# Degree row sums moved from the second attention pass into the encoder gaps, with one chunk left in pass 1

A Trainium2 kernel in raw Bass, reviewed for correctness before it was run.

## The reference

~~~python
import numpy as np
import jax
import jax.numpy as jnp
def _softmax(x, axis=-1):
    return jax.nn.softmax(x, axis=axis)
def _gelu(x):
    return jax.nn.gelu(x, approximate=True)
def _silu(x):
    return jax.nn.silu(x)
def _sigmoid(x):
    return jax.nn.sigmoid(x)
def _layernorm(x, axis=-1, eps=1e-05):
    m = jnp.mean(x, axis=axis, keepdims=True)
    v = jnp.var(x, axis=axis, keepdims=True)
    return (x - m) / jnp.sqrt(v + eps)
def _scatter_add(tgt, idx, src, axis=0):
    return tgt.at[idx].add(src)
def _segment_sum(src, seg, n):
    return jax.ops.segment_sum(src, seg, n)
kernel_name = 'mk_adj_resnorm_d4_adj_r2_817e0f'
def setup_inputs(seed: int=0):
    np.random.seed(seed)
    _w = jnp.asarray
    def _rec_inputs():
        import jax
        import jax.numpy as jnp
        _gk = jax.random.key(seed)
        x = -0.001003 + 1 * jax.random.normal(jax.random.fold_in(_gk, 1), (2048, 256), jnp.float32)
        _w = (1.0 + jnp.arange(2048, dtype=jnp.float32)) ** (-0.5)
        _w = _w / _w.mean()
        _pij = jnp.clip(0.0078125 * _w[:, None] * _w[None, :], 0.0, 1.0)
        _a = jax.random.uniform(jax.random.fold_in(_gk, 2), (2048, 2048)) < _pij
        _a = jnp.logical_or(_a, jnp.eye(2048, dtype=bool))
        _af = _a.astype(jnp.float32)
        adj = _af
        return (x, adj)
    x, adj = _rec_inputs()
    def _L0_gnn_setup():
        import jax, jax.numpy as jnp
        import numpy as np
        N, F, H = (1536, 256, 4)
        D = F // H
        ALPHA = 0.5
        EPS = 1e-06
        def _batchnorm(x, gamma, beta):
            m = jnp.mean(x, axis=0)
            v = jnp.var(x, axis=0)
            return (x - m) * jax.lax.rsqrt(v + EPS) * gamma + beta
        def _masked_softmax(scores, mask):
            s = jnp.where(mask, scores, -jnp.inf)
            att = jax.nn.softmax(s, axis=-1)
            return jnp.where(mask, att, 0.0)
        def _mlp_block(x, Wm, bm, g, b):
            h = jax.nn.elu(x @ Wm.T + bm) + x
            return _batchnorm(h, g, b)
        key = jax.random.key(seed)
        ks = jax.random.split(key, 12)
        X = jax.random.normal(ks[0], (N, F), dtype=jnp.float32)
        eye = jnp.eye(N, dtype=jnp.float32)
        local = (jax.random.uniform(ks[1], (N, N)) < 32.0 / N).astype(jnp.float32)
        local = jnp.clip(local + eye, 0.0, 1.0)
        longr = (jax.random.uniform(ks[2], (N, N)) < 16.0 / N).astype(jnp.float32)
        longr = jnp.clip(longr + eye, 0.0, 1.0)
        W = jax.random.normal(ks[3], (H, D, D), dtype=jnp.float32) * 0.1
        V = jax.random.normal(ks[4], (H, 2, D, 1), dtype=jnp.float32) * 0.1
        return {'X': X, 'local_pattern': local, 'long_range_pattern': longr, 'W': W, 'V': V, 'enc_bn_gamma': jnp.ones((F,), jnp.float32), 'enc_bn_beta': jnp.zeros((F,), jnp.float32), 'enc_mlp_W': jax.random.normal(ks[5], (F, F), dtype=jnp.float32) * 0.02, 'enc_mlp_b': jnp.zeros((F,), jnp.float32), 'enc_mlp_bn_gamma': jnp.ones((F,), jnp.float32), 'enc_mlp_bn_beta': jnp.zeros((F,), jnp.float32), 'dec_mlp_W': jax.random.normal(ks[6], (F, F), dtype=jnp.float32) * 0.02, 'dec_mlp_b': jnp.zeros((F,), jnp.float32), 'dec_mlp_bn_gamma': jnp.ones((F,), jnp.float32), 'dec_mlp_bn_beta': jnp.zeros((F,), jnp.float32)}
    _L0_gnn_all = _L0_gnn_setup()
    _L0_gnn_in = {k: v for k, v in _L0_gnn_all.items() if k in ('W', 'V', 'enc_bn_gamma', 'enc_bn_beta', 'enc_mlp_W', 'enc_mlp_b', 'enc_mlp_bn_gamma', 'enc_mlp_bn_beta', 'dec_mlp_W', 'dec_mlp_b', 'dec_mlp_bn_gamma', 'dec_mlp_bn_beta')}
    del _L0_gnn_all
    def _L1_gnn_setup():
        import jax, jax.numpy as jnp
        import numpy as np
        N = 4096
        DIN = 256
        DOUT = 256
        key = jax.random.key(seed)
        k1, k2, k3 = jax.random.split(key, 3)
        H_in = jax.random.normal(k1, (N, DIN), dtype=jnp.float32)
        u = jax.random.uniform(k2, (N, N), dtype=jnp.float32)
        upper = (u < 0.005).astype(jnp.float32)
        upper = jnp.triu(upper, k=1)
        A = upper + upper.T
        limit = np.sqrt(6.0 / (DIN + DOUT)).astype(np.float32)
        W = jax.random.uniform(k3, (DIN, DOUT), dtype=jnp.float32, minval=-limit, maxval=limit)
        return {'H_in': H_in, 'A': A, 'W': W}
    _L1_gnn_all = _L1_gnn_setup()
    _L1_gnn_in = {k: v for k, v in _L1_gnn_all.items() if k in ('W',)}
    del _L1_gnn_all
    def _L2_gnn_setup():
        import jax, jax.numpy as jnp
        import numpy as np
        N = 4096
        DIM_IN = 256
        DIM_Q = 256
        DIM_K = 256
        key = jax.random.key(seed)
        ks = jax.random.split(key, 9)
        s = 0.02
        return {'x': jax.random.normal(ks[0], (N, DIM_IN), dtype=jnp.float32), 'adj_matrix': jax.random.normal(ks[1], (N, N), dtype=jnp.float32), 'spatial_matrix': jax.random.normal(ks[2], (N, N), dtype=jnp.float32), 'Wq': jax.random.normal(ks[3], (DIM_IN, DIM_Q), dtype=jnp.float32) * s, 'bq': jax.random.normal(ks[4], (DIM_Q,), dtype=jnp.float32) * s, 'Wk': jax.random.normal(ks[5], (DIM_IN, DIM_K), dtype=jnp.float32) * s, 'bk': jax.random.normal(ks[6], (DIM_K,), dtype=jnp.float32) * s, 'Wv': jax.random.normal(ks[7], (DIM_IN, DIM_K), dtype=jnp.float32) * s, 'bv': jax.random.normal(ks[8], (DIM_K,), dtype=jnp.float32) * s}
    _L2_gnn_all = _L2_gnn_setup()
    _L2_gnn_in = {k: v for k, v in _L2_gnn_all.items() if k in ('Wq', 'bq', 'Wk', 'bk', 'Wv', 'bv')}
    del _L2_gnn_all
    def _L3_gnn_setup():
        import jax, jax.numpy as jnp
        import numpy as np
        EPS = 1e-08
        key = jax.random.key(seed)
        k1, k2, k3, k4 = jax.random.split(key, 4)
        N, IN, OUT = (4096, 256, 256)
        x = jax.random.normal(k1, (N, IN), dtype=jnp.float32)
        adj = jax.random.uniform(k2, (N, N), dtype=jnp.float32)
        W = jax.random.normal(k3, (OUT, IN), dtype=jnp.float32) * (1.0 / np.sqrt(IN))
        b = jax.random.normal(k4, (OUT,), dtype=jnp.float32) * 0.01
        return {'x': x, 'adj': adj, 'W': W, 'b': b}
    _L3_gnn_all = _L3_gnn_setup()
    _L3_gnn_in = {k: v for k, v in _L3_gnn_all.items() if k in ('W', 'b')}
    del _L3_gnn_all
    return {'x': x, 'adj': adj, 'L0_gnn_W': _L0_gnn_in['W'], 'L0_gnn_V': _L0_gnn_in['V'], 'L0_gnn_enc_bn_gamma': _L0_gnn_in['enc_bn_gamma'], 'L0_gnn_enc_bn_beta': _L0_gnn_in['enc_bn_beta'], 'L0_gnn_enc_mlp_W': _L0_gnn_in['enc_mlp_W'], 'L0_gnn_enc_mlp_b': _L0_gnn_in['enc_mlp_b'], 'L0_gnn_enc_mlp_bn_gamma': _L0_gnn_in['enc_mlp_bn_gamma'], 'L0_gnn_enc_mlp_bn_beta': _L0_gnn_in['enc_mlp_bn_beta'], 'L0_gnn_dec_mlp_W': _L0_gnn_in['dec_mlp_W'], 'L0_gnn_dec_mlp_b': _L0_gnn_in['dec_mlp_b'], 'L0_gnn_dec_mlp_bn_gamma': _L0_gnn_in['dec_mlp_bn_gamma'], 'L0_gnn_dec_mlp_bn_beta': _L0_gnn_in['dec_mlp_bn_beta'], 'L1_gnn_W': _L1_gnn_in['W'], 'L2_gnn_Wq': _L2_gnn_in['Wq'], 'L2_gnn_bq': _L2_gnn_in['bq'], 'L2_gnn_Wk': _L2_gnn_in['Wk'], 'L2_gnn_bk': _L2_gnn_in['bk'], 'L2_gnn_Wv': _L2_gnn_in['Wv'], 'L2_gnn_bv': _L2_gnn_in['bv'], 'L3_gnn_W': _L3_gnn_in['W'], 'L3_gnn_b': _L3_gnn_in['b']}
def reference(x, adj, L0_gnn_W, L0_gnn_V, L0_gnn_enc_bn_gamma, L0_gnn_enc_bn_beta, L0_gnn_enc_mlp_W, L0_gnn_enc_mlp_b, L0_gnn_enc_mlp_bn_gamma, L0_gnn_enc_mlp_bn_beta, L0_gnn_dec_mlp_W, L0_gnn_dec_mlp_b, L0_gnn_dec_mlp_bn_gamma, L0_gnn_dec_mlp_bn_beta, L1_gnn_W, L2_gnn_Wq, L2_gnn_bq, L2_gnn_Wk, L2_gnn_bk, L2_gnn_Wv, L2_gnn_bv, L3_gnn_W, L3_gnn_b):
    import jax
    import jax.numpy as jnp
    def _L0_gnn_ref(X, local_pattern, long_range_pattern, W, V, enc_bn_gamma, enc_bn_beta, enc_mlp_W, enc_mlp_b, enc_mlp_bn_gamma, enc_mlp_bn_beta, dec_mlp_W, dec_mlp_b, dec_mlp_bn_gamma, dec_mlp_bn_beta):
        import jax, jax.numpy as jnp
        import numpy as np
        N, F, H = (1536, 256, 4)
        D = F // H
        ALPHA = 0.5
        EPS = 1e-06
        def _batchnorm(x, gamma, beta):
            m = jnp.mean(x, axis=0)
            v = jnp.var(x, axis=0)
            return (x - m) * jax.lax.rsqrt(v + EPS) * gamma + beta
        def _masked_softmax(scores, mask):
            s = jnp.where(mask, scores, -jnp.inf)
            att = jax.nn.softmax(s, axis=-1)
            return jnp.where(mask, att, 0.0)
        def _mlp_block(x, Wm, bm, g, b):
            h = jax.nn.elu(x @ Wm.T + bm) + x
            return _batchnorm(h, g, b)
        n = X.shape[0]
        Xh = X.reshape(n, H, D).transpose(1, 0, 2)
        Xw = jnp.einsum('hnd,hde->hne', Xh, W)
        f1 = jnp.einsum('hnd,hd->hn', Xw, V[:, 0, :, 0])
        f2 = jnp.einsum('hnd,hd->hn', Xw, V[:, 1, :, 0])
        sig = jax.nn.sigmoid(f1[:, :, None] + f2[:, None, :])
        lmask = (local_pattern != 0)[None]
        gmask = (long_range_pattern != 0)[None]
        local_att = _masked_softmax(local_pattern[None] * sig, lmask)
        long_att = _masked_softmax(long_range_pattern[None] * sig, gmask)
        att = ALPHA * long_att + (1.0 - ALPHA) * local_att
        Xa = jnp.einsum('hij,hjd->hid', att, Xw)
        Xc = Xa.transpose(1, 0, 2).reshape(n, F)
        Xn = _batchnorm(Xc, enc_bn_gamma, enc_bn_beta)
        emb = _mlp_block(Xn, enc_mlp_W, enc_mlp_b, enc_mlp_bn_gamma, enc_mlp_bn_beta)
        Yh = emb.reshape(n, H, D).transpose(1, 0, 2)
        Y = jnp.einsum('hij,hjd->hid', att, Yh)
        Y = jnp.einsum('hnd,hed->hne', Y, W)
        Yc = Y.transpose(1, 0, 2).reshape(n, F)
        Yc = jax.nn.elu(Yc)
        out = _mlp_block(Yc, dec_mlp_W, dec_mlp_b, dec_mlp_bn_gamma, dec_mlp_bn_beta)
        return out
    def _L1_gnn_ref(H_in, A, W):
        import jax, jax.numpy as jnp
        import numpy as np
        N = 4096
        DIN = 256
        DOUT = 256
        A_ = A + jnp.eye(A.shape[0], dtype=A.dtype)
        d_inv_sqrt = jax.lax.rsqrt(A_.sum(axis=1))
        A_norm = A_ * d_inv_sqrt[:, None] * d_inv_sqrt[None, :]
        H_out = jnp.matmul(jnp.matmul(A_norm, H_in), W)
        return jax.nn.relu(H_out)
    def _L2_gnn_ref(x, adj_matrix, spatial_matrix, Wq, bq, Wk, bk, Wv, bv):
        import jax, jax.numpy as jnp
        import numpy as np
        N = 4096
        DIM_IN = 256
        DIM_Q = 256
        DIM_K = 256
        query = x @ Wq + bq
        key = x @ Wk + bk
        value = x @ Wv + bv
        scale = 1.0 / jnp.sqrt(jnp.asarray(query.shape[-1], dtype=query.dtype))
        a = query @ key.T * scale
        a = a + adj_matrix + spatial_matrix
        attn = jax.nn.softmax(a, axis=-1)
        return attn @ value
    def _L3_gnn_ref(x, adj, W, b):
        import jax, jax.numpy as jnp
        import numpy as np
        EPS = 1e-08
        deg = adj.sum(axis=1)
        dis = (deg + EPS) ** (-0.5)
        a_norm = dis[:, None] * adj * dis[None, :]
        h = a_norm @ x
        return h @ W.T + b
    x = _layernorm(x + _L0_gnn_ref(x, adj, adj, L0_gnn_W, L0_gnn_V, L0_gnn_enc_bn_gamma, L0_gnn_enc_bn_beta, L0_gnn_enc_mlp_W, L0_gnn_enc_mlp_b, L0_gnn_enc_mlp_bn_gamma, L0_gnn_enc_mlp_bn_beta, L0_gnn_dec_mlp_W, L0_gnn_dec_mlp_b, L0_gnn_dec_mlp_bn_gamma, L0_gnn_dec_mlp_bn_beta), axis=-1)
    x = _layernorm(x + _L1_gnn_ref(x, adj, L1_gnn_W), axis=-1)
    x = _layernorm(x + _L2_gnn_ref(x, adj, adj, L2_gnn_Wq, L2_gnn_bq, L2_gnn_Wk, L2_gnn_bk, L2_gnn_Wv, L2_gnn_bv), axis=-1)
    x = _layernorm(x + _L3_gnn_ref(x, adj, L3_gnn_W, L3_gnn_b), axis=-1)
    return x
_drawn_inputs = setup_inputs
def setup_inputs(seed=0):
    import zlib
    import numpy as np
    out = dict(_drawn_inputs(seed))
    spreads = {'L0_gnn_enc_bn_gamma': (1.0, 0.2),
     'L0_gnn_enc_bn_beta': (0.0, 2.0),
     'L0_gnn_enc_mlp_b': (0.0, 0.8),
     'L0_gnn_enc_mlp_bn_gamma': (1.0, 0.2),
     'L0_gnn_enc_mlp_bn_beta': (0.0, 0.423),
     'L0_gnn_dec_mlp_b': (0.0, 0.706),
     'L0_gnn_dec_mlp_bn_gamma': (1.0, 0.2),
     'L0_gnn_dec_mlp_bn_beta': (0.0, 0.1)}
    factors = {'L2_gnn_Wq': 8.0, 'L2_gnn_bq': 8.0, 'L2_gnn_Wk': 8.0, 'L2_gnn_bk': 64.0, 'L3_gnn_b': 6.589}
    for name, (base, spread) in spreads.items():
        noise = np.random.default_rng([zlib.crc32(name.encode()), seed]).standard_normal(out[name].shape)
        drawn = base * np.exp(spread * noise) if base else spread * noise
        out[name] = jnp.asarray(drawn.astype(out[name].dtype))
    for name, factor in factors.items():
        out[name] = (out[name] * factor).astype(out[name].dtype)
    return out
~~~

## The kernel before

This version passed the check below.

Parts that the change does not touch are left out, as marked.

~~~python
from contextlib import ExitStack
import concourse.bass as bass
from concourse import mybir
ACT = mybir.ActivationFunctionType
ALU = mybir.AluOpType
AX = mybir.AxisListType
F32 = mybir.dt.float32
BF16 = mybir.dt.bfloat16
P = 128
N = 2048
F = 256
H = 4
D = F // H
NB = N // P
FB = F // P
CH = 512
NC = N // CH
BPC = CH // P
EPS_BN = 1e-6
EPS_LN = 1e-5
EPS_DEG = 1e-8
MOVING = 96
GB = BPC
NG = NB // GB
TINY = 1e-30
PER_BANK = 6
HEAD_BANKS = 3
W_ENC, W_DEC, W_L1, W_Q, W_K, W_V, W_L3 = range(7)
G_ENC, B_ENC, BIAS_ENC, G_ENC2, B_ENC2, BIAS_DEC, G_DEC, B_DEC, BIAS_Q, BIAS_K = range(10)
def gnn_stack(nc, x, xT, adjT, wbd, wtbd, v0rep, v1, weights, params, rows, out):
    with ExitStack() as ctx:
        def sb(name, shape, dt=F32):
            return ctx.enter_context(nc.sbuf_tensor(name, shape, dt))
        def sem(name):
            return ctx.enter_context(nc.semaphore(name))
# ... lines 36 to 85 left out
        feat_3 = node_b[:, :].rearrange("p (c n) -> p c n", c=FB)
        e_tmp = node_b[:, 0:2 * CH].rearrange("p (k n) -> p k n", k=2)
        r_tmp = node_b[:, 2 * CH:4 * CH].rearrange("p (k n) -> p k n", k=2)
        ax_chunk = node_b[:, 0:FB * CH].rearrange("p (c n) -> p c n", c=FB)
        nodes = node_a[:, :].rearrange("p (b f) -> p b f", b=NB)
        adj_row = node_a[:, :].rearrange("p (k n) -> p k n", k=2)
        f1 = f1_all[:, :].rearrange("p (h n) -> p h n", h=H)
        prob = f1_all[:, 0:2 * N].rearrange("p (k n) -> p k n", k=2)
        prob_t = f1_all[:, 2 * N:4 * N].rearrange("p (k b i) -> p k b i", k=2, b=NB)
        w_flat = w_all[:, :, :, :].rearrange("p w c f -> p (w c f)")
        def bf16_nodes(words):
            return words.bitcast(BF16).rearrange("p (b f) -> p b f", b=NB)
        half = NB * F // 2
        parts = [[bf16_nodes(big[:, s * half:(s + 1) * half]) for s in range(3)],
                 [bf16_nodes(big[:, 0:half]), bf16_nodes(big[:, half:2 * half]), bf16_nodes(w_flat[:, 0:half])]]
        rest = [nodes, w_flat[:, half:half + GB * F].rearrange("p (b f) -> p b f", b=GB)]
        adj_flat = adj_t[:, :, :].rearrange("p b i -> p (b i)")
        diagonal = [adj_flat[:, 0:(NB - 1) * (N + P)].rearrange("p (b i) -> p b i", i=N + P)[:, :, 0:P],
                    adj_flat[:, (NB - 1) * (N + P):].unsqueeze(1)]
        ps = ctx.enter_context(nc.psum_tensor("ps", [P, 8, CH], F32))
        in_x = sem("in_x")
        in_h = sem("in_h")
        in_w = sem("in_w")
        in_res = sem("in_res")
        adj_in = [sem("adj_in0"), sem("adj_in1")]
        adj_cast = sem("adj_cast")
        consts = sem("consts")
        const_a = sem("const_a")
        full = {}
        kept = {}
        for st in ("wv", "f1", "xw", "deg", "xcT", "enc", "emb", "yT", "yw", "dec", "l0",
                   "ax", "z", "x2T", "qk", "v"):
            full[st] = sem("full_" + st)
# ... lines 119 to 166 left out
        PAIR = 2 * NB
        PASS = 2 * PAIR
        block = ctx.enter_context(nc.Block())
        @block.sync
        def _(sp):
            sp.dma_start(wtbd_s[:], wtbd.rearrange("c p e -> p c e")).then_inc(in_h, 16)
            sp.dma_start(v0_s[:], v0rep.rearrange("h p e -> p h e")).then_inc(in_h, 16)
            for c in range(FB):
                sp.dma_start(x_t[:, c, :], xT[c * P:(c + 1) * P, :]).then_inc(in_x, 16)
            for s in range(2):
                sp.dma_start(adj_row[:, s, :], adjT[s * P:(s + 1) * P, :]).then_inc(adj_in[s], 16)
            with sp.Fori(1, NB // 2) as m:
                for s in range(2):
                    sp.wait_ge(adj_cast, 2 * m + s - 1)
                    sp.dma_start(adj_row[:, s, :], adjT[bass.ds((2 * m + s) * P, P), :]).then_inc(adj_in[s], 16)
            sp.wait_ge(att_free, 4 + PASS + 2)
            sp.dma_start(x_now[:], x.rearrange("(b p) f -> p b f", p=P)).then_inc(in_res, 16)
            out_v = out.rearrange("(b p) f -> p b f", p=P)
            with sp.Fori(0, NG) as g:
                sp.wait_ge(ln_done, g + (3 * NG + 1))
                sp.dma_start(out_v[:, bass.ds(g * GB, GB), :], x_now[:, bass.ds(g * GB, GB), :]).then_inc(out_done, 16)
            sp.wait_ge(out_done, 16 * NG)
        @block.gpsimd
        def _(pool):
            pool.memset(ident[:], 0.0).then_inc(const_a, 1)
            pool.memset(eye_b[:], 0.0).then_inc(const_a, 1)
            pool.memset(two_b[:], 0.0).then_inc(const_a, 1)
            pool.memset(zeros_b[:], 0.0).then_inc(consts, 1)
            pool.memset(ones_b[:], 1.0).then_inc(att_free, 4)
            pool.memset(mov_s[:, :, D:D + 1], 1.0).then_inc(consts, 1)
            pool.memset(mov_s[:, :, D + 1:MOVING], 0.0).then_inc(consts, 1)
# ... lines 198 to 215 left out
            def power(dst, src, width):
                nonlocal n
                n += 1
                pool.wait_ge(var_ready, n)
                pool.tensor_tensor(dst, src, minus_half[:, 0:width], ALU.pow).then_inc(rstd_ready, 1)
            def ln_power(ln, g, slot):
                pool.wait_ge(ln_var, g + (NG * ln + 1))
                pool.tensor_tensor(ln_rs[:, slot, :], ln_ve[:, slot, :], minus_half[:], ALU.pow).then_inc(ln_rstd, 1)
            moving(0, 0)
            moving(0, 1)
            power(bn_rs[:], bn_ve[:], FB)
            power(bn_rs[:], bn_ve[:], FB)
            pool.wait_ge(kept["emb"], 4)
            pool.wait_ge(emb_late, 4)
            moving(1, 0)
            moving(1, 1)
            for l, g in ((l, 2 * pair + t) for pair in range(2) for l in range(2) for t in range(2)):
                power(dinv[:, l, g, :], deg_ve[:, l, g, :], GB)
            power(bn_rs[:], bn_ve[:], FB)
            for g in range(NG):
                ln_power(0, g, g % 2)
            with pool.Fori(0, NG) as g:
                ln_power(1, g, 0)
            pool.wait_ge(kept["qk"], 8)
            for b in range(2):
                pool.tensor_copy(q_blk[:, b], feat_2[:, :, b * P:(b + 1) * P]).then_inc(q_ready, 1)
            def q_copies(g):
                for t in range(GB):
                    if isinstance(g, int) and g * GB + t + 2 >= NB:
                        continue
                    pool.wait_ge(s_full, GB * g + (t + 1))
                    pool.tensor_copy(q_blk[:, t % 2], feat_2[:, :, bass.ds((GB * g + (t + 2)) * P, P)]).then_inc(q_ready, 1)
            with pool.Fori(0, NG - 1) as g:
                q_copies(g)
# ... lines 250 to 255 left out
        def _(act):
            act.dma_start(v1_s[:], v1.rearrange("c p e -> p c e")).then_inc(in_h, 16)
            act.dma_start(wbd_x[:, :, 0:P], wbd.rearrange("c p e -> p c e")).then_inc(in_h, 16)
            def drain(st, dsts):
                for k, (dst, src) in enumerate(dsts):
                    act.wait_ge(full[st], k + 1)
                    act.activation(dst, src, ACT.Copy).then_inc(kept[st], 1)
            def head_dst(buf):
                return [(buf[:, c, i * CH:(i + 1) * CH], ps[:, c * NC + i, :]) for c in range(FB) for i in range(NC)]
            def keep_f1(h):
                for i in range(NC):
                    act.wait_ge(full["f1"], NC * h + i + 1)
                    act.activation(f1[:, h, i * CH:(i + 1) * CH], ps[:, NC * h + i, :], ACT.Copy).then_inc(kept["f1"], 1)
            keep_f1(0)
            def attention(ps_no, pair, between=None):
                g0 = PASS * ps_no + PAIR * pair
                def tanhs(m, k, free=False):
                    for t in (k, k + 1):
                        if g0 == 0 and isinstance(m, int) and k == 0:
# ... lines 275 to 282 left out
                        act.activation(att_tile(ps_no, pair, m, t), f1[:, h:h + 1, :], ACT.Tanh, scale=0.5,
                                       bias=f2_half[:, bass.ds(2 * m + k // 2, 1), h]).then_inc(tanh_done, 1)
                def expo(m, t):
                    act.wait_ge(tanh_done, 4 * m + (g0 + t + 1))
                    tile = att_tile(ps_no, pair, m, t)
                    act.activation(tile, tile, ACT.Exp, scale=0.5).then_inc(exp_done, 1)
                def two_tiles(m, k, free=False):
                    tanhs(m, k, free)
                    expo(m, k)
                    expo(m, k + 1)
                start = 0
                if g0 == 0:
                    two_tiles(0, 0)
                    two_tiles(0, 2)
                    start = 1
                if between is not None:
                    two_tiles(0, 0, free=True)
                    between[0]()
                    tanhs(0, 2, free=True)
                    expo(0, 2)
                    between[1]()
                    expo(0, 3)
                    two_tiles(1, 0, free=True)
                    two_tiles(1, 2)
                    start = 2
                with act.Fori(start, NB // 2) as m:
                    two_tiles(m, 0)
                    two_tiles(m, 2)
            attention(0, 0)
            act.wait_ge(full["f1"], H * NC)
            act.wait_ge(full["xw"], NB)
            act.dma_start(par[:], params).then_inc(in_w, 16)
            act.dma_start(w_all[:], weights).then_inc(in_w, 16)
            act.dma_start(row_s[:], rows).then_inc(in_w, 16)
            act.wait_ge(f1_late, 2 * NC)
            attention(0, 1)
            elu_n = 0
            def elu_parts(st, bias):
                nonlocal elu_n
                for k in range(8):
                    b = par[:, bias, k % FB:k % FB + 1] if bias is not None else 0.0
                    act.wait_ge(full[st], k + 1)
                    if elu_n >= 2:
                        act.wait_ge(elu_free, elu_n - 1)
                    act.activation(e_tmp[:, elu_n % 2, :], ps[:, k, :], ACT.Exp, bias=b).then_inc(elu_e, 1)
                    act.activation(r_tmp[:, elu_n % 2, :], ps[:, k, :], ACT.Relu, bias=b).then_inc(kept[st], 1)
                    elu_n += 1
            def encode():
                drain("xcT", head_dst(feat_1))
                act.wait_ge(in_w, 48)
                elu_parts("enc", BIAS_ENC)
                act.wait_ge(elu_done, 8)
            def late_emb():
                for k in range(4, 8):
                    act.wait_ge(full["emb"], k + 1)
                    act.activation(yh[:, 2 * k:2 * k + 2, :], ps[:, k, :].rearrange("p (b f) -> p b f", b=2), ACT.Copy)\
                        .then_inc(emb_late, 1)
            attention(1, 0, between=(encode, late_emb))
            attention(1, 1)
            drain("yT", head_dst(feat_1))
            elu_parts("yw", None)
            elu_parts("dec", BIAS_DEC)
            for t in range(NG + 2):
                if t < NG:
                    act.wait_ge(ln_shift_ready, t + 1)
                    for b in range(GB):
                        o = (b % 2) * F
                        ins = act.activation(x_now[:, GB * t + b, :], ps[:, 2 * t + b // 2, o:o + F], ACT.Identity,
                                             scale=ln_rs[:, t % 2, b:b + 1], bias=ln_shift[:, t % 2, b:b + 1])
                    ins.then_inc(ln_done, 1)
                for s in (1, 2, 0):
                    g = t - s
                    if 0 <= g < NG:
                        rows_g = slice(g * GB, (g + 1) * GB)
                        act.wait_ge(cut_rest[s], g + 1)
                        act.activation(parts[0][s][:, rows_g, :], rest[0][:, rows_g, :], ACT.Copy).then_inc(part_ready[s], 1)
            def drain_ax(layer):
                with act.Fori(0, NC) as m:
                    for c in range(FB):
                        act.wait_ge(full["ax"], FB * m + (8 * layer + c + 1))
                        if c == 0:
                            act.wait_ge(full["z"], 2 * m + (8 * layer + 2))
                        act.activation(ax_chunk[:, c, :], ps[:, c, :], ACT.Copy).then_inc(kept["ax"], 1)
            drain_ax(0)
            drain("x2T", [(feat_1[:, c, i * CH:(i + 1) * CH], ps[:, chunk_bank(i) + c, :])
                          for i in range(NC) for c in range(FB)])
            def softmax_exp(ib, b):
                act.wait_ge(max_ready, ib + 1)
                act.activation(prob[:, b, :], ps[:, 0:4, :], ACT.Exp, bias=neg_max[:, b:b + 1],
                               accum_out=row_sum[:, bass.ds(ib, 1)]).then_inc(p_ready, 1)
            def drains(ib, b):
                for q, bank in ((0, 4), (2, 6)):
                    act.wait_ge(t_full, 4 * ib + (q + 1))
                    act.activation(prob_t[:, b, q * BPC:(q + 1) * BPC, :],
                                   ps[:, bank, :].rearrange("p (k i) -> p k i", k=BPC),
                                   ACT.Copy).then_inc(t_act, 1)
            softmax_exp(0, 0)
            with act.Fori(0, NB // 2 - 1) as m:
# ... lines 381 to 389 left out
        def _(v):
            steps = 0
            def step(ins):
                nonlocal steps
                steps += 1
# ... lines 395 to 400 left out
            v.wait_ge(in_h, 64)
            v.tensor_copy(wv0_s[:], ps[:, 7, :].rearrange("p (h e) -> p h e", h=H)).then_inc(kept["wv"], 1)
            v.wait_ge(full["wv"], 2)
            v.tensor_copy(wbd_x[:, :, P:P + 2], ps[:, 6, 0:4].rearrange("p (c e) -> p c e", c=FB)).then_inc(kept["wv"], 1)
            for b in range(NB):
                v.wait_ge(full["xw"], b + 1)
                src = ps[:, xw_bank(b), 0:FB * (P + 2)].rearrange("p (c e) -> p c e", c=FB)
                v.tensor_scalar(f2_half[:, b, :].rearrange("p (c e) -> p c e", c=FB), src[:, :, P:P + 2], 0.5, None,
                                ALU.mult).then_inc(f2_kept, 1)
                v.tensor_copy(yh[:, b, :].rearrange("p (c e) -> p c e", c=FB), src[:, :, 0:P]).then_inc(kept["xw"], 1)
            def mask_tile(ps_no, pair, m, k):
                g0 = PASS * ps_no + PAIR * pair
                row = adj_t[:, bass.ds(2 * m + k // 2, 1), :]
                if g0 == 0 and k % 2 == 0:
                    v.wait_ge(adj_in[k // 2], 16 * m + 16)
                    v.tensor_copy(row, adj_row[:, k // 2:k // 2 + 1, :]).then_inc(adj_cast, 1)
                    v.wait_ge(adj_cast, 2 * m + (k // 2 + 1))
                v.wait_ge(exp_done, 4 * m + (g0 + k + 1))
                tile = att_tile(ps_no, pair, m, k)
                for o in (0, N // 2):
                    v.tensor_tensor(tile[:, :, o:o + N // 2], tile[:, :, o:o + N // 2], row[:, :, o:o + N // 2],
                                    ALU.mult).then_inc(mask_done, 1)
            def mask(ps_no, pair, first=0):
                first_way = ps_no == 0 and pair == 0
                peel = first or first_way or (ps_no and not pair)
                for k in range(first, 4 if peel else 0):
                    mask_tile(ps_no, pair, 0, k)
                    if first_way:
                        for n in (2 * k, 2 * k + 1):
                            v.wait_ge(full["f1"], 2 * NC + n + 1)
                            v.tensor_copy(f1[:, 2 + n // NC, (n % NC) * CH:(n % NC + 1) * CH], ps[:, 6 + n % 2, :])\
                                .then_inc(f1_late, 1)
                with v.Fori(1 if peel else 0, NB // 2) as m:
                    for k in range(4):
                        mask_tile(ps_no, pair, m, k)
            def take_head(ps_no, pair, h2):
                wid = D + 1
# ... lines 438 to 455 left out
            pows = 0
            def bn_measure(buf, k, heads_first=False):
                c, i = divmod(k, NC) if heads_first else divmod(k, FB)[::-1]
                return v.bn_stats(bn_st[:, c, i, :], buf[:, c, i * CH:(i + 1) * CH])
            def batchnorm(buf, gain, shift, ins):
# ... lines 461 to 464 left out
                step(ins)
                v.tensor_scalar(bn_ve[:], bn_mv[:, :, 1], EPS_BN, None, ALU.add).then_inc(var_ready, 1)
                pows += 1
                v.wait_ge(rstd_ready, pows)
                step(v.tensor_tensor(bn_a[:], bn_rs[:], par[:, gain, :], ALU.mult))
                for c in range(FB):
# ... lines 471 to 473 left out
                for o in (0, N // 2):
                    for c in range(FB):
                        cols = buf[:, c, o:o + N // 2]
                        v.tensor_scalar(cols, cols, bn_a[:, c:c + 1], bn_b[:, c:c + 1], ALU.mult, ALU.subtract)\
                            .then_inc(bn_done, 1)
            elu_n = 0
            def elu_join(st, dst, residual, measure=False, heads_first=False):
                nonlocal elu_n
                for k in range(8):
# ... lines 483 to 486 left out
                    v.scalar_tensor_tensor(cols, e_tmp[:, elu_n % 2, :], 1.0, r_tmp[:, elu_n % 2, :], ALU.min,
                                           ALU.add).then_inc(elu_free, 1)
                    elu_n += 1
                    v.wait_ge(elu_free, elu_n)
                    if residual is not None:
                        ins = v.scalar_tensor_tensor(cols, cols, -1.0, residual[:, c, i * CH:(i + 1) * CH], ALU.add, ALU.add)
                    else:
                        ins = v.tensor_scalar(cols, cols, -1.0, None, ALU.add)
                    ins.then_inc(elu_done, 1)
                    if measure and k:
                        v.wait_ge(elu_done, elu_n - 1)
                        bn_measure(dst, k - 1)
                if measure:
                    v.wait_ge(elu_done, elu_n)
                    return bn_measure(dst, 7)
            def self_loops(op):
                for blocks in diagonal:
                    v.tensor_tensor(blocks, blocks, eye_b[:].unsqueeze(1).broadcast_to([P, blocks.shape[1], P]), op)\
                        .then_inc(loops_set, 1)
            def take_degrees(pair):
                nonlocal pows
                banks = ps[:, 6:8, :].rearrange("p k (t i) -> p (k t) i", i=P)
                blocks = slice(2 * BPC * pair, 2 * BPC * (pair + 1))
                v.wait_ge(full["deg"], NB // 2 * (pair + 1))
                step(v.tensor_tensor(banks, banks, ident[:].unsqueeze(1).broadcast_to([P, 2 * BPC, P]), ALU.mult))
                v.tensor_reduce(deg[:, blocks], banks, AX.X, ALU.add).then_inc(kept["deg"], 1)
                v.wait_ge(kept["deg"], pair + 1)
                for l, add in enumerate((1.0, EPS_DEG)):
                    for g in (2 * pair, 2 * pair + 1):
                        v.tensor_scalar(deg_ve[:, l, g, :], deg[:, g * GB:(g + 1) * GB], add, None, ALU.add)\
                            .then_inc(var_ready, 1)
                        pows += 1
            mask(0, 0)
            change_pair(0)
            mask(0, 1, first=1)
            take_head(0, 1, 0)
            take_head(0, 1, 1)
            v.wait_ge(in_w, 48)
            for k in range(8):
                v.wait_ge(kept["xcT"], k + 1)
                last = bn_measure(feat_1, k, heads_first=True)
            batchnorm(feat_1, G_ENC, B_ENC, last)
            last = elu_join("enc", feat_2, feat_1, measure=True)
            batchnorm(feat_2, G_ENC2, B_ENC2, last)
            for k in range(4):
                v.wait_ge(full["emb"], k + 1)
                v.tensor_copy(yh[:, 2 * k:2 * k + 2, :], ps[:, k, :].rearrange("p (b f) -> p b f", b=2))\
                    .then_inc(kept["emb"], 1)
            mask(1, 0)
            change_pair(1)
            for k in range(1, 4):
                mask_tile(1, 1, 0, k)
            take_degrees(0)
            mask(1, 1, first=4)
            take_head(1, 1, 0)
            take_head(1, 1, 1)
            take_degrees(1)
            self_loops(ALU.add)
            elu_join("yw", feat_2, None, heads_first=True)
            last = elu_join("dec", feat_1, feat_2, measure=True)
            batchnorm(feat_1, G_DEC, B_DEC, last)
            def ln_measure(ln, g, slot):
                wait_apart(ln_stats, g + (NG * ln + 1))
                for t in range(GB):
                    ins = v.bn_aggr(ln_mv[:, slot, t, :], ln_st[:, slot, t, :])
                ins.then_inc(ln_aggr, 1)
                v.wait_ge(ln_aggr, g + (NG * ln + 1))
                v.tensor_scalar(ln_ve[:, slot, :], ln_mv[:, slot, :, 1], EPS_LN, None, ALU.add).then_inc(ln_var, 1)
            def ln_apply(ln, g, slot):
                v.wait_ge(ln_rstd, g + (NG * ln + 1))
                for t in range(GB):
                    row = x_now[:, bass.ds(GB * g + t, 1), :]
                    ins = v.tensor_scalar(row, row, ln_mv[:, slot, t, 0:1], ln_rs[:, slot, t:t + 1],
                                          ALU.subtract, ALU.mult)
                ins.then_inc(ln_done, 1)
            def cut_scale(cut, ln, g, rem):
                v.wait_ge(ln_done, g + (NG * ln + 1))
                v.tensor_tensor(rem, x_now[:, bass.ds(GB * g, GB), :],
                                dinv[:, cut, bass.ds(g, 1), :].rearrange("p a b -> p (a b)").unsqueeze(2).broadcast_to([P, GB, F]),
                                ALU.mult).then_inc(cut_rest[0], 1)
            def cut_less(cut, g, s, rem):
                v.wait_ge(part_ready[s - 1], g + (NG * cut + 1))
                v.tensor_tensor(rem, rem, parts[cut][s - 1][:, bass.ds(GB * g, GB), :], ALU.subtract).then_inc(cut_rest[s], 1)
            def l0_stats(g):
                v.wait_ge(full["l0"], 2 * g + 2)
# ... lines 572 to 577 left out
            for t in range(NG + 2):
                if t < NG:
# ... lines 580 to 582 left out
                    v.scalar_tensor_tensor(ln_shift[:, t % 2, :], ln_mv[:, t % 2, :, 0], -1.0, ln_rs[:, t % 2, :],
                                           ALU.mult, ALU.mult).then_inc(ln_shift_ready, 1)
                    if t + 1 < NG:
                        ln_measure(0, t + 1, (t + 1) % 2)
# ... lines 587 to 631 left out
            def keep_values(k):
                v.wait_ge(full["v"], k + 1)
                v.tensor_tensor(nodes[:, 2 * k:2 * k + 2, :], ps[:, 4 + k % 4, :].rearrange("p (b f) -> p b f", b=2),
                                row_s[:, 0:1, :].broadcast_to([P, 2, F]), ALU.add).then_inc(kept["v"], 1)
            def row_max(ib, b):
                v.wait_ge(s_full, ib + 1)
                v.tensor_reduce(neg_max[:, b:b + 1], ps[:, 0:4, :], AX.XY, ALU.max, negate=True).then_inc(max_ready, 1)
            def tail(ib, b):
                for q, bank in ((1, 5), (3, 4)):
                    v.wait_ge(t_full, 4 * ib + (q + 1))
                    v.tensor_copy(prob_t[:, b, q * BPC:(q + 1) * BPC, :],
                                  ps[:, bank, :].rearrange("p (k i) -> p k i", k=BPC)).then_inc(t_dve, 1)
            def finish(ib, t):
                v.wait_ge(p_ready, ib + 1)
                v.reciprocal(row_inv[:, bass.ds(ib, 1)], row_sum[:, bass.ds(ib, 1)]).then_inc(inv_ready, 1)
                v.wait_ge(o_full, ib + 1)
                v.wait_ge(inv_ready, ib + 1)
                v.scalar_tensor_tensor(x_now[:, bass.ds(ib, 1), :], ps[:, 7:8, 0:F], row_inv[:, bass.ds(ib, 1)],
                                       x_now[:, bass.ds(ib, 1), :], ALU.mult, ALU.add).then_inc(o_kept, 1)
                wait_apart(o_kept, ib + 1)
                ins = v.bn_stats(ln_st[:, 0:1, t, :], x_now[:, bass.ds(ib, 1), :])
                if t == GB - 1:
                    ins.then_inc(ln_stats, 1)
            def attend_group(g):
# ... lines 656 to 663 left out
                for s in range(3):
                    if s:
                        cut_less(1, g, s, rest[1])
                    v.wait_ge(cut_rest[s], g + (NG + 1))
                    v.tensor_copy(parts[1][s][:, bass.ds(GB * g, GB), :], rest[1]).then_inc(part_ready[s], 1)
            for k in range(4):
                keep_values(k)
# ... lines 671 to 676 left out
            for g in range(NG):
                rows_g = x_now[:, g * GB:(g + 1) * GB, :]
                v.tensor_tensor(rows_g, rows_g, row_s[:, 1:2, :].broadcast_to([P, GB, F]), ALU.add).then_inc(biased, 1)
            v.wait_ge(biased, NG)
            gcn_tail(1, 3)
        @block.tensor
        def _(pe):
            def feature_product(st, w, src, first=lambda k: None):
                for i in range(NC):
                    for e in range(FB):
                        k = i * FB + e
                        first(k)
                        for f in range(FB):
                            mm = pe.matmul(ps[:, k, :], w_all[:, w, f, e * P:(e + 1) * P],
                                           src[:, f, i * CH:(i + 1) * CH], start=f == 0, stop=f == FB - 1)
                        mm.then_inc(full[st], 1)
            def heads_to_features(st, ps_no):
                for c in range(FB):
                    for i in range(NC):
                        k = c * NC + i
                        pe.wait_ge(acc_kept, 4 * ps_no + (3 if k < HEAD_BANKS else 4))
                        if ps_no and k >= 6:
                            pe.wait_ge(kept["deg"], 2)
                        for t in range(BPC):
                            mm = pe.transpose(ps[:, k, t * P:(t + 1) * P],
                                              nodes[:, i * BPC + t, c * P:(c + 1) * P], ident[:])
                        mm.then_inc(full[st], 1)
            def to_nodes(st, src, first=lambda k: None):
                for k in range(8):
                    first(k)
                    for b in (2 * k, 2 * k + 1):
                        for c in range(FB):
                            mm = pe.transpose(ps[:, k, (b % 2) * F + c * P:(b % 2) * F + (c + 1) * P],
                                              src[:, c, b * P:(b + 1) * P], ident[:])
                    mm.then_inc(full[st], 1)
            def keep_warm(bank, products):
                for _ in range(products):
                    pe.matmul(ps[:, bank, :], zeros_b[:, 0:P], zeros_b[:], start=True, stop=True, skip_group_check=True)
# ... lines 715 to 724 left out
            pe.wait_ge(in_x, 32)
            def f1_chunk(h, i, bank):
                pe.matmul(ps[:, bank, :], wv0_s[:, h, :], x_t[:, h // 2, i * CH:(i + 1) * CH],
                          start=True, stop=True).then_inc(full["f1"], 1)
            def xw_block(b):
                if b > 4:
# ... lines 731 to 733 left out
                for c in range(FB):
                    mm = pe.matmul(ps[:, xw_bank(b), c * (P + 2):(c + 1) * (P + 2)], x_t[:, c, b * P:(b + 1) * P],
                                   wbd_x[:, c, :], start=True, stop=True)
                mm.then_inc(full["xw"], 1)
            pe.wait_ge(kept["wv"], 2)
            xw_block(0)
            for i in range(NC):
                f1_chunk(0, i, i)
            pe.wait_ge(kept["xw"], 1)
            for i in range(NC):
                f1_chunk(1, i, 4 + i)
            for b in range(1, NB):
                xw_block(b)
            def attend(ps_no, pair):
                wid = D + 1
                g0 = PASS * ps_no + PAIR * pair
                def open_banks(banks):
                    for b in banks:
                        pe.matmul(ps[:, b, :], zeros_b[:, 0:P], zeros_b[:], start=True, stop=True, skip_group_check=True)
                def tile(m, k):
                    pe.wait_ge(mov_ready, 4 * m + (g0 + k + 1))
                    for b in range(NB):
                        if b % (NB // 2) == 0:
                            pe.wait_ge(mask_done, 8 * m + (2 * (g0 + k) + b // (NB // 2) + 1))
                        o = (b % PER_BANK) * wid
                        mm = pe.matmul(ps[:, HEAD_BANKS * (k % 2) + b // PER_BANK, o:o + MOVING],
                                       att_tile(ps_no, pair, m, k)[:, :, b * P:(b + 1) * P], mov_s[:, k, :],
                                       start=False, stop=True, skip_group_check=True)
                    mm.then_inc(att_free, 1)
                def degrees(m):
                    for u in range(2):
                        for t in range(2):
                            mm = pe.matmul(ps[:, 6 + t, :], ones_b[:],
                                           adj_t[:, bass.ds(2 * m + u, 1), (2 * pair + t) * CH:(2 * pair + t + 1) * CH],
                                           start=False, stop=True, skip_group_check=True)
                    mm.then_inc(full["deg"], 1)
                for k in range(4):
                    if not g0 and k == 0:
                        pe.wait_ge(kept["xw"], NB)
                        pe.wait_ge(kept["f1"], 2 * NC)
                    if k < 2:
                        if g0:
                            pe.wait_ge(acc_kept, 2 * (2 * ps_no + pair - 1) + k + 1)
                        open_banks(range(HEAD_BANKS * k, HEAD_BANKS * (k + 1)))
                    if not g0:
                        for n in (2 * k, 2 * k + 1):
                            if k:
                                pe.wait_ge(f1_late, n - 1)
                            f1_chunk(2 + n // NC, n % NC, 6 + n % 2)
                    tile(0, k)
                if ps_no:
                    if pair:
                        pe.wait_ge(kept["deg"], 1)
                    open_banks((6, 7))
                    degrees(0)
                with pe.Fori(1, NB // 2) as m:
                    for k in range(4):
                        tile(m, k)
                    if ps_no:
                        degrees(m)
            pe.wait_ge(consts, 6)
            attend(0, 0)
            attend(0, 1)
            heads_to_features("xcT", 0)
            pe.wait_ge(in_w, 48)
            pe.wait_ge(kept["xcT"], 8)
            keep_warm(0, 22)
            feature_product("enc", W_ENC, feat_1, first=lambda k: pe.wait_ge(bn_done, 2 * (k // 4) + 2))
            def emb_ready(k):
                pe.wait_ge(bn_done, 4 + 2 * (k // 4) + 2)
                pe.wait_ge(kept["enc"], k + 1)
            pe.wait_ge(kept["enc"], 1)
            keep_warm(0, 36)
            to_nodes("emb", feat_2, first=emb_ready)
            pe.wait_ge(kept["emb"], 4)
            pe.wait_ge(emb_late, 4)
            attend(1, 0)
            attend(1, 1)
            heads_to_features("yT", 1)
            for c in range(FB):
                for i in range(NC):
                    pe.wait_ge(kept["yT"], c * NC + i + 1)
                    pe.matmul(ps[:, c * NC + i, :], wtbd_s[:, c, :], feat_1[:, c, i * CH:(i + 1) * CH],
                              start=True, stop=True).then_inc(full["yw"], 1)
            def dec_ready(k):
                pe.wait_ge(kept["yw"], k + 1)
# ... lines 820 to 826 left out
            for k in range(8):
                pe.wait_ge(bn_done, 8 + 2 * (k // 4) + 2)
                for b in (2 * k, 2 * k + 1):
                    for c in range(FB):
# ... lines 831 to 873 left out
            def x2_chunk(i):
                pe.wait_ge(ln_done, NG + i + 1)
                for c in range(FB):
# ... lines 877 to 879 left out
                    mm.then_inc(full["x2T"], 1)
            def qk_chunk(w, i, first):
                for e in range(FB):
                    first(i * FB + e)
# ... lines 884 to 900 left out
            for i in range(NC - 1):
                qk_chunk(W_Q, i, lambda k: pe.wait_ge(kept["x2T"], FB * (k // FB + 1)))
            x2_chunk(NC - 1)
            qk_chunk(W_Q, NC - 1, lambda k: pe.wait_ge(kept["x2T"], 8))
            for i in range(NC):
                qk_chunk(W_K, i, lambda k: pe.wait_ge(kept["qk"], k + 1))
            def scores(ib, b, free):
                pe.wait_ge(q_ready, ib + 1)
# ... lines 909 to 917 left out
                mm.then_inc(s_full, 1)
            def values(ib, b, first=False):
                pe.wait_ge(p_ready, ib + 1)
                for q, bank in enumerate((4, 5, 6, 4)):
# ... lines 922 to 959 left out
def kernel(x, adj, L0_gnn_W, L0_gnn_V, L0_gnn_enc_bn_gamma, L0_gnn_enc_bn_beta, L0_gnn_enc_mlp_W,
# ... lines 961 to 966 left out
    W, V = np.asarray(L0_gnn_W), np.asarray(L0_gnn_V)
# ... lines 968 to 971 left out
    for h in range(H):
# ... lines 973 to 977 left out
        v1[c, rows, r] = V[h, 1, :, 0]
    def blocks(w):
        return np.asarray(w).reshape(FB, P, F).transpose(1, 0, 2)
    weights = np.stack([blocks(np.asarray(L0_gnn_enc_mlp_W).T), blocks(np.asarray(L0_gnn_dec_mlp_W).T),
# ... lines 982 to 993 left out
    aps = {k: nc.dram_tensor("in_" + k, a.shape, mybir.dt.from_np(a.dtype), kind="ExternalInput").ap()
           for k, a in arrays.items()}
    out = nc.dram_tensor("out", (N, F), F32, kind="ExternalOutput").ap()
# ... lines 997 to 1000 left out
~~~

## The change

The node degrees used to be accumulated in PSUM banks 6 and 7 over both pairs of the second attention pass. This version computes three of the four 512-column chunks on the tensor engine while it waits in the encoder block, in place of most of the warm-up products. The scalar engine parks those rows in buffers that are idle at that time (`v0_s`, `wv0_s`, `q_blk`). Only the last chunk is still accumulated, in bank 6 during pass 1, pair 0, and the vector engine extracts the diagonals one chunk at a time.

~~~diff
--- before.py
+++ after.py
@@ -98,8 +98,10 @@
         half = NB * F // 2
         parts = [[bf16_nodes(big[:, s * half:(s + 1) * half]) for s in range(3)],
                  [bf16_nodes(big[:, 0:half]), bf16_nodes(big[:, half:2 * half]), bf16_nodes(w_flat[:, 0:half])]]
         rest = [nodes, w_flat[:, half:half + GB * F].rearrange("p (b f) -> p b f", b=GB)]
+        deg_rows = [t[:, :, :].rearrange("p a b -> p (a b)") for t in (v0_s, wv0_s)] \
+            + [q_blk[:, :, :, :].rearrange("p a b c -> p (a b c)")]
         adj_flat = adj_t[:, :, :].rearrange("p b i -> p (b i)")
         diagonal = [adj_flat[:, 0:(NB - 1) * (N + P)].rearrange("p (b i) -> p b i", i=N + P)[:, :, 0:P],
                     adj_flat[:, (NB - 1) * (N + P):].unsqueeze(1)]
         ps = ctx.enter_context(nc.psum_tensor("ps", [P, 8, CH], F32))
@@ -228,9 +230,9 @@
             pool.wait_ge(kept["emb"], 4)
             pool.wait_ge(emb_late, 4)
             moving(1, 0)
             moving(1, 1)
-            for l, g in ((l, 2 * pair + t) for pair in range(2) for l in range(2) for t in range(2)):
+            for g, l in ((g, l) for g in range(NG) for l in range(2)):
                 power(dinv[:, l, g, :], deg_ve[:, l, g, :], GB)
             power(bn_rs[:], bn_ve[:], FB)
             for g in range(NG):
                 ln_power(0, g, g % 2)
@@ -298,10 +300,11 @@
                 if between is not None:
                     two_tiles(0, 0, free=True)
                     between[0]()
                     tanhs(0, 2, free=True)
+                    between[1]()
                     expo(0, 2)
-                    between[1]()
+                    between[2]()
                     expo(0, 3)
                     two_tiles(1, 0, free=True)
                     two_tiles(1, 2)
                     start = 2
@@ -326,19 +329,24 @@
                         act.wait_ge(elu_free, elu_n - 1)
                     act.activation(e_tmp[:, elu_n % 2, :], ps[:, k, :], ACT.Exp, bias=b).then_inc(elu_e, 1)
                     act.activation(r_tmp[:, elu_n % 2, :], ps[:, k, :], ACT.Relu, bias=b).then_inc(kept[st], 1)
                     elu_n += 1
+            def keep_degrees(chunk, bank):
+                act.wait_ge(full["deg"], chunk + 1)
+                act.activation(deg_rows[chunk], ps[:, bank, :], ACT.Copy).then_inc(kept["deg"], 1)
             def encode():
                 drain("xcT", head_dst(feat_1))
+                keep_degrees(0, 7)
                 act.wait_ge(in_w, 48)
                 elu_parts("enc", BIAS_ENC)
+                keep_degrees(1, 1)
                 act.wait_ge(elu_done, 8)
             def late_emb():
                 for k in range(4, 8):
                     act.wait_ge(full["emb"], k + 1)
                     act.activation(yh[:, 2 * k:2 * k + 2, :], ps[:, k, :].rearrange("p (b f) -> p b f", b=2), ACT.Copy)\
                         .then_inc(emb_late, 1)
-            attention(1, 0, between=(encode, late_emb))
+            attention(1, 0, between=(encode, lambda: keep_degrees(2, 5), late_emb))
             attention(1, 1)
             drain("yT", head_dst(feat_1))
             elu_parts("yw", None)
             elu_parts("dec", BIAS_DEC)
@@ -421,9 +429,9 @@
                     v.tensor_tensor(tile[:, :, o:o + N // 2], tile[:, :, o:o + N // 2], row[:, :, o:o + N // 2],
                                     ALU.mult).then_inc(mask_done, 1)
             def mask(ps_no, pair, first=0):
                 first_way = ps_no == 0 and pair == 0
-                peel = first or first_way or (ps_no and not pair)
+                peel = first or first_way
                 for k in range(first, 4 if peel else 0):
                     mask_tile(ps_no, pair, 0, k)
                     if first_way:
                         for n in (2 * k, 2 * k + 1):
@@ -502,21 +510,17 @@
             def self_loops(op):
                 for blocks in diagonal:
                     v.tensor_tensor(blocks, blocks, eye_b[:].unsqueeze(1).broadcast_to([P, blocks.shape[1], P]), op)\
                         .then_inc(loops_set, 1)
-            def take_degrees(pair):
+            def take_degrees(chunk, row):
                 nonlocal pows
-                banks = ps[:, 6:8, :].rearrange("p k (t i) -> p (k t) i", i=P)
-                blocks = slice(2 * BPC * pair, 2 * BPC * (pair + 1))
-                v.wait_ge(full["deg"], NB // 2 * (pair + 1))
-                step(v.tensor_tensor(banks, banks, ident[:].unsqueeze(1).broadcast_to([P, 2 * BPC, P]), ALU.mult))
-                v.tensor_reduce(deg[:, blocks], banks, AX.X, ALU.add).then_inc(kept["deg"], 1)
-                v.wait_ge(kept["deg"], pair + 1)
+                row = row.rearrange("p (t i) -> p t i", i=P)
+                step(v.tensor_tensor(row, row, ident[:].unsqueeze(1).broadcast_to([P, BPC, P]), ALU.mult))
+                step(v.tensor_reduce(deg[:, chunk * BPC:(chunk + 1) * BPC], row, AX.X, ALU.add))
                 for l, add in enumerate((1.0, EPS_DEG)):
-                    for g in (2 * pair, 2 * pair + 1):
-                        v.tensor_scalar(deg_ve[:, l, g, :], deg[:, g * GB:(g + 1) * GB], add, None, ALU.add)\
-                            .then_inc(var_ready, 1)
-                        pows += 1
+                    v.tensor_scalar(deg_ve[:, l, chunk, :], deg[:, chunk * BPC:(chunk + 1) * BPC], add, None, ALU.add)\
+                        .then_inc(var_ready, 1)
+                    pows += 1
             mask(0, 0)
             change_pair(0)
             mask(0, 1, first=1)
             take_head(0, 1, 0)
@@ -531,17 +535,23 @@
             for k in range(4):
                 v.wait_ge(full["emb"], k + 1)
                 v.tensor_copy(yh[:, 2 * k:2 * k + 2, :], ps[:, k, :].rearrange("p (b f) -> p b f", b=2))\
                     .then_inc(kept["emb"], 1)
-            mask(1, 0)
+            for k in range(4):
+                mask_tile(1, 0, 0, k)
+            v.wait_ge(kept["deg"], NC - 1)
+            for chunk in range(NC - 1):
+                take_degrees(chunk, deg_rows[chunk])
+            mask(1, 0, first=4)
             change_pair(1)
             for k in range(1, 4):
                 mask_tile(1, 1, 0, k)
-            take_degrees(0)
+            v.wait_ge(full["deg"], NC - 1 + NB // 2)
+            take_degrees(NC - 1, ps[:, 6, :])
+            v.memset(pause[:], 0.0).then_inc(kept["deg"], 1)
             mask(1, 1, first=4)
             take_head(1, 1, 0)
             take_head(1, 1, 1)
-            take_degrees(1)
             self_loops(ALU.add)
             elu_join("yw", feat_2, None, heads_first=True)
             last = elu_join("dec", feat_1, feat_2, measure=True)
             batchnorm(feat_1, G_DEC, B_DEC, last)
@@ -694,10 +704,10 @@
                 for c in range(FB):
                     for i in range(NC):
                         k = c * NC + i
                         pe.wait_ge(acc_kept, 4 * ps_no + (3 if k < HEAD_BANKS else 4))
-                        if ps_no and k >= 6:
-                            pe.wait_ge(kept["deg"], 2)
+                        if ps_no and k == 6:
+                            pe.wait_ge(kept["deg"], NC)
                         for t in range(BPC):
                             mm = pe.transpose(ps[:, k, t * P:(t + 1) * P],
                                               nodes[:, i * BPC + t, c * P:(c + 1) * P], ident[:])
                         mm.then_inc(full[st], 1)
@@ -743,8 +753,14 @@
             for i in range(NC):
                 f1_chunk(1, i, 4 + i)
             for b in range(1, NB):
                 xw_block(b)
+            def degree_products(chunk, bank, blocks):
+                whole = len(blocks) == NB
+                for j in blocks:
+                    mm = pe.matmul(ps[:, bank, :], ones_b[:], adj_t[:, bass.ds(j, 1), chunk * CH:(chunk + 1) * CH],
+                                   start=whole and j == 0, stop=not whole or j == NB - 1, skip_group_check=True)
+                mm.then_inc(full["deg"], 1)
             def attend(ps_no, pair):
                 wid = D + 1
                 g0 = PASS * ps_no + PAIR * pair
                 def open_banks(banks):
@@ -759,15 +775,8 @@
                         mm = pe.matmul(ps[:, HEAD_BANKS * (k % 2) + b // PER_BANK, o:o + MOVING],
                                        att_tile(ps_no, pair, m, k)[:, :, b * P:(b + 1) * P], mov_s[:, k, :],
                                        start=False, stop=True, skip_group_check=True)
                     mm.then_inc(att_free, 1)
-                def degrees(m):
-                    for u in range(2):
-                        for t in range(2):
-                            mm = pe.matmul(ps[:, 6 + t, :], ones_b[:],
-                                           adj_t[:, bass.ds(2 * m + u, 1), (2 * pair + t) * CH:(2 * pair + t + 1) * CH],
-                                           start=False, stop=True, skip_group_check=True)
-                    mm.then_inc(full["deg"], 1)
                 for k in range(4):
                     if not g0 and k == 0:
                         pe.wait_ge(kept["xw"], NB)
                         pe.wait_ge(kept["f1"], 2 * NC)
@@ -780,31 +789,39 @@
                             if k:
                                 pe.wait_ge(f1_late, n - 1)
                             f1_chunk(2 + n // NC, n % NC, 6 + n % 2)
                     tile(0, k)
-                if ps_no:
-                    if pair:
-                        pe.wait_ge(kept["deg"], 1)
-                    open_banks((6, 7))
-                    degrees(0)
+                last_degrees = ps_no and not pair
+                if last_degrees:
+                    open_banks((6,))
+                    degree_products(NC - 1, 6, (0, 1))
                 with pe.Fori(1, NB // 2) as m:
                     for k in range(4):
                         tile(m, k)
-                    if ps_no:
-                        degrees(m)
+                    if last_degrees:
+                        degree_products(NC - 1, 6, (2 * m, 2 * m + 1))
             pe.wait_ge(consts, 6)
             attend(0, 0)
             attend(0, 1)
             heads_to_features("xcT", 0)
             pe.wait_ge(in_w, 48)
             pe.wait_ge(kept["xcT"], 8)
-            keep_warm(0, 22)
-            feature_product("enc", W_ENC, feat_1, first=lambda k: pe.wait_ge(bn_done, 2 * (k // 4) + 2))
+            degree_products(0, 7, range(NB))
+            keep_warm(0, 6)
+            def enc_ready(k):
+                pe.wait_ge(bn_done, 2 * (k // 4) + 2)
+                if k == 7:
+                    pe.wait_ge(kept["deg"], 1)
+            feature_product("enc", W_ENC, feat_1, first=enc_ready)
             def emb_ready(k):
                 pe.wait_ge(bn_done, 4 + 2 * (k // 4) + 2)
                 pe.wait_ge(kept["enc"], k + 1)
-            pe.wait_ge(kept["enc"], 1)
-            keep_warm(0, 36)
+                if k in (1, 5):
+                    pe.wait_ge(kept["deg"], 2 + k // 5)
+            pe.wait_ge(kept["enc"], 6)
+            degree_products(1, 1, range(NB))
+            degree_products(2, 5, range(NB))
+            keep_warm(0, 4)
             to_nodes("emb", feat_2, first=emb_ready)
             pe.wait_ge(kept["emb"], 4)
             pe.wait_ge(emb_late, 4)
             attend(1, 0)
~~~

## The check

The check is the build for the chip, then a run in the instruction-level simulator with its race detector on. The run must end, and the outputs must be finite and agree with the reference within bounds. The ways it can end:

A. it passes
B. a data race: two accesses to the same memory (SBUF, PSUM or DRAM) that nothing orders, a PSUM bank conflict among them
C. a semaphore race: a wait that different increments can meet, or an increment or clear that is not ordered with a wait and can change what the wait sees
D. deadlock or hang: instructions wait on each other for ever, whether the build finds the cycle, the simulator stops, or the run times out
E. NaN or inf turns up in an output or on the way
F. wrong values: finite, but they differ from the reference by more than the check allows
G. a read of memory that was never written or still holds another tile's data, or an access out of bounds
H. the build refuses the kernel: no space, an operand or instruction that the hardware rules do not allow, or a check of the builder such as low-precision accumulation
I. the chip stops the program with an error

## The review, before the run

**Counts on `full["deg"]`.** Chunks 0, 1 and 2 give one increment each, on the last matmul of 16. In `attend(1, 0)`, chunk 3 gives one before the loop and seven inside `pe.Fori(1, NB // 2)`, so the total is 11. The vector engine waits for `NC - 1 + NB // 2` = 11. `last_degrees` is false for pass 0 and for pair 1, so nothing else increments it.

**Counts on `kept["deg"]`.** The scalar engine gives 1, 2 and 3. The vector engine waits for 3 before it gives 4 with the `pause` memset, so the two producers are ordered. The tensor engine waits for 1 (enc k=7), 2 (emb k=1), 3 (emb k=5, since `2 + k // 5` = 3) and 4 (yT k=6).

**PSUM banks.**
- Bank 7, chunk 0: written after `pe.wait_ge(kept["xcT"], 8)`. It is reused by enc k=7 only after `kept["deg"]` reaches 1.
- Banks 1 and 5, chunks 1 and 2: `pe.wait_ge(kept["enc"], 6)` means both Exp and Relu have read banks 0 to 5. emb k=1 and k=5 wait for their drains. The scalar engine may still be reading banks 6 and 7, which are not written then.
- Bank 0, `keep_warm`: its enc contents are already drained.
- Bank 6, chunk 3: emb k=6 was drained under `emb_late` 4, and `open_banks((6,))` sets the bits over all 512 columns before the `start=False` products. `attend(1, 1)` uses only banks 0 to 5, so the vector engine owns bank 6 during `take_degrees(NC - 1, ...)`. yT k=6 waits for 4. Dropping the wait at k=7 is sound, because bank 7 no longer holds degrees.
- Whole chunks use `start` only at j=0. Partial ones evaluate `whole and j == 0` to False without comparing a loop register.

**Deadlock.** `keep_degrees(0, 7)` needs the tensor engine, which needs only the xcT drains and the weights. `keep_degrees(1, 1)` follows all enc drains, so the wait for 6 is met. `keep_degrees(2, 5)` follows `tanhs(0, 2, free=True)`, which already came before the late emb drains, so it cannot depend on those drains. Vector mask tiles 2 and 3 wait on Exp instructions placed after these drains, and the drains do not need those masks.

**Parking buffers.** `v0_s` and `wv0_s` are last read by the wv and f1 products. Those precede the matmul whose `full["deg"]` increment releases the scalar write. After the vector engine's in-place multiply, `q_blk` is next written by the pool engine, after `pool.wait_ge(kept["qk"], 8)` and after the pool has waited on `var_ready` for chunk 2. All three flatten to 512 columns.

**`adj_t` and `ones_b`.** Every cast into `adj_t` precedes a `mask_done` that pass 0 waited on. The wait for 11 stands before `self_loops`, so no degree read meets the diagonal write. The `ones_b` memset is ordered through `att_free` and pass 0.

**Power order.** The vector engine emits, per chunk, l=0 then l=1. The pool iterates `for g in range(NG) for l in range(2)`, which is the same order. The total is 2 + 8 + 1 on both sides.

**Masks.** Four explicit tiles and then `mask(1, 0, first=4)` cover m=0 once, then m=1 to 7.

**Same-engine hazards.** The in-place multiply and the reduce are both wrapped in `step`, so the reads of `deg` are ordered. The bank 6 release follows both.

**Numerics.** Sums of 0/1 values up to 2048 are exact in fp32, provided that the parking buffers are fp32.

**Least trust.** The declarations of `q_blk`, `v0_s`, `wv0_s` and `pause` are not shown. A `q_blk` that shares storage with a live buffer would break chunk 2. The handle-style indexing `q_blk[:, :, :, :]` matches real tensors such as `w_all`, and a query operand copied from `feat_2` is most likely fp32.

A 0.88, B 0.04, C 0.015, D 0.015, E 0.005, F 0.02, G 0.005, H 0.015, I 0.005

Forecast: A

## The result

The version passed the check.

## Why

The pass agrees with every ordering that can be traced through the changed lines.

**PSUM banks in the encoder gaps.** Chunk 0 uses bank 7 after `pe.wait_ge(kept["xcT"], 8)`, and enc k=7 uses that bank again only after `pe.wait_ge(kept["deg"], 1)`. Chunks 1 and 2 use banks 1 and 5 behind `pe.wait_ge(kept["enc"], 6)`. That count is reached after the Relu of k=5, so the scalar engine has finished with banks 0 to 5. Transposes k=1 and k=5 wait for `2 + k // 5`, which is 2 and 3. Had the old `pe.wait_ge(kept["enc"], 1)` stayed, the chunk products could have overwritten enc results in banks 1 and 5 while Exp and Relu still needed them (not run).

**Bank 6.** `emb_late` at 4 means the scalar engine has drained emb k=6. `open_banks((6,))` then writes zeros over all 512 columns with `start=True`, so the following products with `start=False` add onto those zeros. The PSUM page of the Trainium skill states this rule for the written bits. In pair 1 `last_degrees` is false, so no product writes bank 6 while the vector engine multiplies it in place. With degree products left in pair 1 and the old `pe.wait_ge(kept["deg"], 1)` in front of them taken away, the tensor and vector engines could meet in that bank (not run).

**Semaphore counts.** `full["deg"]` gets 3 from the whole chunks, 1 before the loop of `attend(1, 0)` and 7 inside it. The total of 11 is what `NC - 1 + NB // 2` asks for. `kept["deg"]` gets 3 from the scalar engine and a fourth from the `pause` memset. The vector engine waits for 3 before it gives the fourth, so the increments that meet each wait are fixed.

**Handshake with the pool engine.** Each power waits on a running count of `var_ready`, so both sides must use one order. The vector engine now works chunk by chunk, l=0 and then l=1, and the pool loop was changed to `for g in range(NG) for l in range(2)`. With the old pool order, the second degree power would read `deg_ve[:, 0, 1, :]` when only `deg_ve[:, 0, 0, :]` and `deg_ve[:, 1, 0, :]` were sure to have been announced (not run).

**Progress.** In code order the scalar engine does `encode`, `tanhs(0, 2, free=True)`, `keep_degrees(2, 5)`, `expo(0, 2)`, `late_emb` and `expo(0, 3)`. emb k=5 waits for the chunk 2 drain. That drain needs only products issued before `to_nodes`. The tanh in front of it also preceded `late_emb` in the version that passed, and `attend(1, 0)` waits for `late_emb`. So that tanh does not depend on `attend(1, 0)`. Lines 275 to 282 of `tanhs` are left out, so its waits cannot all be read; no cycle is visible, and the run ended.

**Parking buffers.** The wv and f1 products precede, on the tensor engine, the products that release the scalar writes to `v0_s` and `wv0_s`. After `take_degrees`, the next visible write to `q_blk` follows `pool.wait_ge(kept["qk"], 8)` and the pool's waits for chunk 2 in `var_ready`.

The declarations of `v0_s`, `wv0_s`, `q_blk` and `pause` are left out, as are parts of the bodies of `step` and `take_head`. The pass shows that they caused no failure. It does not show their dtypes, or how much slack they leave. Whether the wait for `NC` before yT k=6 is needed, or `acc_kept` already orders it, is not settled.

## On a chip

The pass says nothing of speed: the `TensorE: Matmul & The Clock Gate` page of the Trainium skill makes the array clock depend on recent activity, and whether 16 + 6 and 32 + 4 products keep the array as warm as 22 and 36 did was not measured. Nothing shown reports a run on a chip.

## The review in hindsight

The forecast was right. The deciding step was the count of `full["deg"]` as 3 + 1 + 7 against the wait for 11, together with the four steps of `kept["deg"]` matched one by one to the waits on banks 7, 1, 5 and 6.

The check of the `var_ready` order between the vector and pool engines mattered as much, because a mismatch there would leave every total correct.

The review rightly placed its remaining doubt on the declarations of the parking buffers, which are not printed. One small omission is that it closed `keep_warm` on bank 0 only for the second gap. The first, `keep_warm(0, 6)`, is covered by `pe.wait_ge(kept["xcT"], 8)` in the same way.

## What to carry to other kernels

When work moves into an idle gap, list for each borrowed bank and buffer its last earlier reader and its next writer, and find the wait that covers each. Where two engines keep step through a running count, compare the order of the items on both sides as well as the totals. When one semaphore gains a second producer, check that the increments that meet each wait are fixed, for example because the second waits for the first to finish. Before products that only accumulate, check that a starting product has cleared the written bits of the bank since its last use, or that the columns they will write hold zeros.
